# A change to a kernel

A Trainium2 kernel in raw Bass. Each change is traced through the code before it is run; then its result is given, and at the end why.

## The inputs

From the reference program:

~~~python
kernel_name = 'mk_xattn_ffn_d1_seqx_r4_45e52d'
~~~

The reference program's inputs, by name, type and shape:

~~~text
x: float32 [16, 112, 1024]
ctx_4096: float32 [16, 375, 1024]
L0_xattn_wq: float32 [1024, 1024]
L0_xattn_wk: float32 [256, 1024]
L0_xattn_wv: float32 [256, 1024]
L0_xattn_wo: float32 [1024, 1024]
L0_xattn_ln_w: float32 [1024]
L0_ffn_weight: float32 [1024, 1024]
L0_ffn_bias: float32 [1024]
L0_ffn_gate_w: float32 [8, 1024]
L0_ffn_in_channel_scale: float32 [8, 1024]
L0_ffn_out_channel_scale: float32 [8, 1024]
~~~

## The kernel

This version passes the check below. Parts that the changes do not touch are left out, as marked.

~~~python
from contextlib import ExitStack
import numpy as np
import concourse.bass as bass
from concourse import mybir
F32 = mybir.dt.float32
F32R = mybir.dt.float32r
ALU = mybir.AluOpType
ACT = mybir.ActivationFunctionType
AX = mybir.AxisListType.X
P = 128
B, Q, D = 16, 112, 1024
K, KP = 375, 376
NH, NG, HD = 32, 8, 32
REP = NH // NG
NC = D // P
KC = 3
KCS = K // KC
# ... lines 18 to 21 left out
NE = 8
EPS = 1e-5
SCALE = float(HD) ** -0.5
VW = 2 * HD + 2
TT = 128
NT = T // TT
HALF = D // 2
NDB = B - 2
EROWS = 72
def f(ap):
    return ap.bitcast(F32)
def ctx_view(spare):
    return spare[:, 0:NC * KP].rearrange("p (c k) -> p c k", c=NC)
def phase_queries(nc, x, wq_t, ln_w, wkv_t, ctx_t, q_scr, ident, kv_hi, kv_lo, spare, c_in):
    with ExitStack() as ctx:
        sb = lambda n, s, d=F32: ctx.enter_context(nc.sbuf_tensor(n, s, d))
        sem = lambda n: ctx.enter_context(nc.semaphore(n))
        w_raw = sb("q_w_raw", [P, 2, D])
        raw = [w_raw[:, 0, :], w_raw[:, 1, :], spare[:, 0:D], spare[:, D:2 * D]]
# ... lines 41 to 44 left out
        x_n = sb("q_x_n", [Q, 2, D])
        stats = sb("q_stats", [Q, 2, 12])
        mv = sb("q_mv", [Q, 2, 2])
        rstd = sb("q_rstd", [Q, 2, 1])
# ... lines 49 to 54 left out
        xp = ctx.enter_context(nc.psum_tensor("q_xp", [P, 2, 512], F32))
# ... lines 56 to 64 left out
        xn_ready = sem("q_xn_ready")
        xp_ready = sem("q_xp_ready")
        xhi_ready = sem("q_xhi_ready")
        xlo_ready = sem("q_xlo_ready")
# ... lines 69 to 78 left out
        with nc.Block() as block:
# ... lines 80 to 130 left out
            def _(dve):
# ... lines 132 to 155 left out
                def split_x(b):
                    grp, t0 = b // GB, (b % GB) * Q
                    dve.wait_ge(xhi_ready, b + 1)
                    dst = xt_lo[grp % 2][:, :, t0:t0 + Q].rearrange("p (k c) t -> p k c t", k=2)
                    hi = f(xt_hi[grp % 2][:, :, t0:t0 + Q]).rearrange("p (k c) t -> p k c t", k=2)
                    src = xp[:, :, 0:4 * Q].rearrange("p k (c t) -> p k c t", c=4)
                    dve.tensor_tensor(dst, src, hi, ALU.subtract).then_inc(xlo_ready, 1)
# ... lines 163 to 191 left out
            def _(act):
                def split_w(i):
                    act.wait_ge(w_in[i % 4], 16 * (i // 4 + 1))
                    if i < NC:
                        act.activation(w_hi[:, i, :], raw[i % 4], ACT.Copy, scale=lnw[:, i:i + 1]).then_inc(whi_ready, 1)
                    else:
                        act.copy(kv_hi[:, kv_piece(i - NC), :],
                                 raw[i % 4].rearrange("p (c h) -> p c h", c=2)).then_inc(whi_ready, 1)
                def split_x(b):
                    grp, t0 = b // GB, (b % GB) * Q
                    act.wait_ge(xp_ready, b + 1)
                    if grp >= 2:
                        act.wait_ge(q_mm, NG * (grp - 1))
                    dst = xt_hi[grp % 2][:, :, t0:t0 + Q].rearrange("p (k c) t -> p k c t", k=2)
                    src = xp[:, :, 0:4 * Q].rearrange("p k (c t) -> p k c t", c=4)
                    act.copy(dst, src).then_inc(xhi_ready, 1)
# ... lines 208 to 212 left out
                for kind, i in steps():
                    if kind == "x":
                        split_x(i)
                    elif kind == "q":
# ... lines 217 to 219 left out
                        act.copy(q_hi[i % 4][:], qp[i % 4][:, 0:QG]).then_inc(qhi_ready, 1)
# ... lines 221 to 223 left out
            def _(pe):
                for kind, i in [("x", b) for b in range(GB)] + steps():
                    if kind == "x":
                        pe.wait_ge(xn_ready, i + 1)
                        if i >= 1:
                            pe.wait_ge(xlo_ready, i)
                        for c in range(NC):
                            mm = pe.transpose(xp[:, c // 4, (c % 4) * Q:(c % 4 + 1) * Q],
                                              x_n[:, i % 2, c * P:(c + 1) * P], ident[0:Q, 0:Q])
                        mm.then_inc(xp_ready, 1)
                    elif kind == "q":
                        grp, g = i // NG, i % NG
                        if g == 0:
                            pe.wait_ge(xlo_ready, GB * (grp + 1))
                        if i >= 4:
                            pe.wait_ge(qlo_ready, i - 3)
                        for c in range(NC):
# ... lines 241 to 247 left out
                            mm = pe.matmul(out, wl, xh, start=False, stop=(c == NC - 1))
                        mm.then_inc(q_mm, 1)
def tile_views(spare):
    return [spare[:, i * D:(i + 1) * D].rearrange("p (c t) -> p c t", c=NC) for i in range(3)]
def load_attention(sp, views, o_scr, r_scr, t0, at_in, reps=range(REP)):
    a, b, r1 = views
    for r in reps:
        rows = slice(HD * r, HD * r + HD)
        sp.dma_start(a[rows, :, :], o_scr[0:HD, :, r, bass.ds(t0, TT)]).then_inc(at_in, 16)
        sp.dma_start(b[rows, :, :], o_scr[HD:2 * HD, :, r, bass.ds(t0, TT)]).then_inc(at_in, 16)
        sp.dma_start(r1[rows, :, :], r_scr[:, :, r, bass.ds(t0, TT)].broadcast_to([HD, NC, TT])).then_inc(at_in, 16)
# ... lines 259 to 261 left out
def phase_attention(nc, ctx_t, q_scr, o_scr, ident, w_hi, w_lo, wo_raw, spare, c_in, wo_t, r_scr, w_in, at_in):
    with ExitStack() as ctx:
        sb = lambda n, s, d=F32: ctx.enter_context(nc.sbuf_tensor(n, s, d))
        ps = lambda n, s: ctx.enter_context(nc.psum_tensor(n, s, F32))
        sem = lambda n: ctx.enter_context(nc.semaphore(n))
# ... lines 267 to 299 left out
        neg_ready = sem("a_neg_ready")
# ... lines 301 to 310 left out
        den_in = sem("a_den_in")
        den_rec = sem("a_den_rec")
# ... lines 313 to 317 left out
        def schedule(eng, emit):
            for n in range(-3, PEEL):
                emit(n, n, n % 2, 0)
            with eng.Fori(PEEL // 2, PEEL // 2 + LOOPS) as j:
                emit(None, 2 * j, 0, j)
                emit(None, 2 * j + 1, 1, j)
            for n in range(PEEL + 2 * LOOPS, B):
                emit(n, n, n % 2, 0)
        def on(static, ahead):
            return static is None or 0 <= static + ahead < B
# ... lines 328 to 350 left out
        NDEN = NDB * Q // 4
        den = spare[:, 2 * D:2 * D + NDEN]
        o_tok = o_scr.rearrange("v g r b q -> v g r (b q)")
        with nc.Block() as block:
            @block.sync
            def _(sp):
                def prefetch(s, g):
# ... lines 358 to 360 left out
                    if s == B - 2 and g == 1:
                        for i in range(2):
                            sp.wait_ge(o_out[i], 16 * NDB * NG // 2)
                        sp.dma_start(den, denominators(o_tok, 2 * HD, 0, NDB)).then_inc(den_in, 16)
                    if s == B - 2 and g == 5:
                        sp.wait_ge(den_rec, 1)
                        sp.dma_start(denominators(r_scr, 0, 0, NDB), den).then_inc(r_out, 16)
# ... lines 368 to 391 left out
                def emit(s, n, par, j):
                    for g in range(NG):
                        if g >= 2 and on(s, 0):
                            sp.wait_ge(o_ready, NG * n + g - 1)
                            store_o(n, g - 2)
                        if g < 2 and on(s, -1):
                            sp.wait_ge(o_ready, NG * n + g - 1)
                            store_o(n - 1, NG - 2 + g)
                        if g == 0 and on(s, 1):
                            if on(s, -1):
                                sp.wait_ge(b_mm, NG * n)
                            load_q(n + 1, 1 - par, 1)
                            sp.wait_ge(k_lo_ready, 2 * (n + 1) + 2)
                            stack_k(1 - par, 1)
                        if g == 2 and on(s, 3) and s != -3:
                            sp.wait_ge(c_hi_ready, 4 * (n + 3))
                            sp.wait_ge(c_lo_ready, 4 * (n + 3))
                            sp.dma_start(c_raw, ctx_t[n + 3]).then_inc(c_in, 16)
                        if g == 1 and on(s, 0):
                            sp.wait_ge(t_ready, 2 * (n + 1))
                            shift(par, 1)
                        if g == 4 and on(s, 2):
                            if on(s, 0):
                                sp.wait_ge(b_mm, NG * n + 4)
                            load_q(n + 2, par, 0)
                            sp.wait_ge(k_lo_ready, 2 * (n + 2) + 1)
                            stack_k(par, 0)
                        if g == 6 and on(s, 1):
                            sp.wait_ge(t_ready, 2 * (n + 1) + 1)
                            shift(1 - par, 0)
                        prefetch(s, g)
                schedule(sp, emit)
# ... lines 424 to 429 left out
            def _(pe):
                def scores_rows(s, b, par, jj, g, p):
# ... lines 432 to 436 left out
                    elif g > 0:
                        pe.wait_ge(a_max, 2 * g + p - 1)
                    for i in range(2):
                        r = 2 * p + i
                        mm = pe.matmul(row_banks(s, p)[0:Q, i, 0:KP], q_st[par][0:96, g, r * Q:(r + 1) * Q],
                                       k_st[par][0:96, g, :], start=True, stop=True)
                    mm.then_inc(a_mm, 1)
                def scores_cols(s, b, par, g):
# ... lines 445 to 450 left out
                    for c in range(KC):
                        mm = pe.matmul(b_ps[0:KCS, c, 0:REP * Q], k_st[par][:, g, c * KCS:(c + 1) * KCS],
                                       q_st[par][:, g, :], start=True, stop=True)
                    mm.then_inc(b_mm, 1)
                def pv(s, b, par, g):
# ... lines 456 to 460 left out
                    for c in range(KC):
                        w = v_st[par][:, c, g, :]
                        pe.matmul(o_ps[0:VW, 0:REP * Q], w, p_hi[g % 2][:, c, :], start=(c == 0), stop=False)
                        mm = pe.matmul(o_ps[0:VW, 0:REP * Q], w, p_lo[g % 2][:, c, :], start=False, stop=(c == KC - 1))
                    mm.then_inc(pv_mm, 1)
                def max_turn(s, b, h, bank):
                    pe.wait_ge(neg_ready, 2 * b + h + 1)
                    pe.transpose(bank[0:32, 0:Q], neg_max[:, h, :], ident[0:Q, 0:Q]).then_inc(t_mm, 1)
                def v_part(s, n, par, job, part):
# ... lines 470 to 472 left out
                    if part == 0:
                        if job == 0 and s == 0:
                            pe.wait_ge(k_lo_ready, 2 * (n + 1) + 1)
                        elif job == 0 and s != -2:
# ... lines 477 to 481 left out
                        elif job == 2:
                            pe.wait_ge(t_ready, 2 * n + 2)
                    cpar = 0 if s == -2 else 1 - par
                    for st in range(8 * part, 8 * part + 8):
# ... lines 486 to 490 left out
                        mm = pe.matmul(v_bank(par, job)[0:KCS, 0:NG * HD], a, w, start=(st == 0), stop=(st == 23))
                    if part == 2:
                        mm.then_inc(v_mm, 1)
                def k_part(s, n, par, job, part):
                    if not on(s, 2):
                        return
                    if part == 0 and job == 0:
                        if on(s, 0):
                            pe.wait_ge(t_ready, 2 * n + 2)
                        elif s == -1:
# ... lines 501 to 506 left out
                    for st in range(8 * part, 8 * part + 8):
# ... lines 508 to 512 left out
                        mm = pe.matmul(k_bank(par, job)[:, 0:KP], w, a, start=(st == 0), stop=(st == 23))
                    if part == 2:
                        mm.then_inc(k_mm, 1)
# ... lines 516 to 520 left out
                def emit(s, n, par, j):
                    if s == -1:
                        pe.wait_ge(ones_ready, 4)
                    for g in range(NG):
                        if on(s, 1) and not on(s, 0):
                            scores_rows(None if s is None else s + 1, n + 1, 1 - par, pair(s, par, j, 1), g, 0)
                        if g == 1 and on(s, 0):
                            pe.wait_ge(k_lo_ready, 2 * (n + 2) if on(s, 1) else 2 * B)
                            pe.wait_ge(t_ready, 2 * n + 1)
                            max_turn(s, n, 1, ring[1 - par])
                        if g == 6 and on(s, 1):
                            pe.wait_ge(v_lo_ready, KC if s == -1 else KC * (n + 1) + 2)
                            max_turn(s, n + 1, 0, ring[par])
                        if on(s, 0):
                            scores_cols(s, n, par, g)
                            if on(s, 1) and g != 2:
                                scores_rows(None if s is None else s + 1, n + 1, 1 - par, pair(s, par, j, 1), g, 0)
                        if g >= 2 and on(s, 0):
                            pv(s, n, par, g - 2)
                        if g < 2 and on(s, -1):
                            pv(None if s is None else s - 1, n - 1, 1 - par, NG - 2 + g)
                        if on(s, 0) and on(s, 1) and g == 2:
                            scores_rows(None if s is None else s + 1, n + 1, 1 - par, pair(s, par, j, 1), g, 0)
                        kv_piece(s, n, par, 2 * g)
                        if on(s, 1):
                            scores_rows(None if s is None else s + 1, n + 1, 1 - par, pair(s, par, j, 1), g, 1)
                        kv_piece(s, n, par, 2 * g + 1)
                schedule(pe, emit)
# ... lines 549 to 551 left out
            def _(dve):
                for i in range(2):
                    dve.memset(f(v_st[i][:, :, :, 2 * HD:VW]), 1.0).then_inc(ones_ready, 1)
                def row_maxima(s, b, g, p):
                    dve.wait_ge(a_mm, 16 * b + 2 * g + p + 1)
                    dve.tensor_reduce(row_max[:, g // 4, (g % 4) * 4 + 2 * p:(g % 4) * 4 + 2 * p + 2],
                                      row_banks(s, p)[0:Q, 0:2, 0:K], AX, ALU.max).then_inc(a_max, 1)
                def negate(s, b, h):
# ... lines 560 to 562 left out
                    dve.tensor_scalar(neg_max[:, h, 0:16].bitcast(F32R), row_max[:, h, :], -1.0, None, ALU.mult).then_inc(neg_step, 1)
                    dve.wait_ge(neg_step, 2 * b + h + 1)
                    dve.scalar_tensor_tensor(out=neg_max[:, h, 16:32], in0=row_max[:, h, :], scalar=-1.0,
                                             in1=neg_max[:, h, 0:16], op0=ALU.mult, op1=ALU.subtract).then_inc(neg_ready, 1)
# ... lines 567 to 571 left out
                def split_p(s, b, g):
# ... lines 573 to 576 left out
                    if s == B - 1:
# ... lines 578 to 580 left out
                        dve.tensor_tensor(p_lo[g % 2][:], p_f[g % 2][:], f(p_hi[g % 2][:]), ALU.subtract).then_inc(p_lo_ready, 1)
                def split_v(s, n, par, job):
                    b = v_batch(s, n)
                    if b is not None:
# ... lines 585 to 587 left out
                        dve.tensor_tensor(v[:, job, :, HD:2 * HD], src, f(v[:, job, :, 0:HD]),
                                          ALU.subtract).then_inc(v_lo_ready, 1)
                def split_k(b, bank, job):
                    dve.wait_ge(k_hi_ready, 2 * b + job + 1)
                    dve.tensor_tensor(k_lo[:, job, :], bank[:, 0:KP], f(k_hi[:, job, :]),
                                      ALU.subtract).then_inc(k_lo_ready, 1)
                def split_ctx(b, par, h):
                    dve.wait_ge(c_hi_ready, 4 * b + h + 1)
                    cs = slice(2 * h, 2 * h + 2)
                    dve.tensor_tensor(c_lo[par][:, cs, :], c_raw[:, cs, :], f(c_hi[par][:, cs, :]), ALU.subtract).then_inc(c_lo_ready, 1)
                def emit(s, n, par, j):
                    for g in range(NG):
# ... lines 600 to 612 left out
                        if s == B - 2 and g == 4:
                            dve.wait_ge(den_in, 16)
                            dve.reciprocal(den, den).then_inc(den_rec, 1)
# ... lines 616 to 621 left out
                        if on(s, 1):
                            row_maxima(None if s is None else s + 1, n + 1, g, 1)
                            if g == 3:
                                negate(None if s is None else s + 1, n + 1, 0)
                            if g == 7:
                                negate(None if s is None else s + 1, n + 1, 1)
# ... lines 628 to 635 left out
                schedule(dve, emit)
            @block.gpsimd
            def _(pool):
                for i in range(2):
                    pool.memset(f(k_st[i][96:98, :, :]), 1.0).then_inc(ones_ready, 1)
                def emit(s, n, par, j):
                    for g in range(NG):
                        if on(s, 0) and s != B - 1:
                            pool.wait_ge(p_hi_ready, NG * n + g + 1)
                            pool.tensor_tensor(p_lo[g % 2][:], p_f[g % 2][:], f(p_hi[g % 2][:]), ALU.subtract).then_inc(p_lo_ready, 1)
                schedule(pool, emit)
            @block.scalar
            def _(act):
                def exponentials(s, b, g):
# ... lines 650 to 652 left out
                    act.activation(p_f[g % 2][:], b_ps[0:KCS, :, 0:REP * Q], ACT.Exp, scale=SCALE).then_inc(exp_ready, 1)
                def take_o(s, b, g):
# ... lines 655 to 657 left out
                    act.copy(o_sb[g % 2][:], o_ps[0:VW, 0:REP * Q]).then_inc(o_ready, 1)
                def take_v(s, n, par, job):
                    b = v_batch(s, n)
                    if b is not None:
# ... lines 662 to 665 left out
                        act.copy(v_st[0 if s == -2 else 1 - par][:, job, :, 0:HD], src).then_inc(v_hi_ready, 1)
                def take_k(s, b, par, jj, job):
# ... lines 668 to 670 left out
                    act.copy(k_hi[:, job, :], k_bank(par, job)[:, 0:KP]).then_inc(k_hi_ready, 1)
                def split_ctx(s, b, par, h):
# ... lines 673 to 676 left out
                    act.copy(c_hi[par][:, cs, :], c_raw[:, cs, :]).then_inc(c_hi_ready, 1)
                def emit(s, n, par, j):
                    ahead = lambda k: None if s is None else s + k
                    for g in range(NG):
                        if on(s, 0):
                            exponentials(s, n, g)
                        if g >= 2 and on(s, 0):
                            take_o(s, n, g - 2)
                        if g < 2 and on(s, -1):
                            take_o(ahead(-1), n - 1, NG - 2 + g)
                        if g in (1, 4, 6):
                            take_v(s, n, par, (1, 4, 6).index(g))
                        if g in (3, 7) and on(s, 2):
                            take_k(ahead(2), n + 2, par, pair(s, par, j, 3), (3, 7).index(g))
                        for q, k in ctx_splits(s, g):
                            split_ctx(ahead(k), n + k, (par + k) % 2, q)
                schedule(act, emit)
                take_o(B - 1, B - 1, NG - 2)
                take_o(B - 1, B - 1, NG - 1)
def phase_output(nc, x, wf_t, bias, gate_t, in_scale, out_scale, o_scr, r_scr, out, ident, wo_raw, spare,
                 w_in, at_in):
    with ExitStack() as ctx:
        sb = lambda n, s, d=F32: ctx.enter_context(nc.sbuf_tensor(n, s, d))
        ps = lambda n, s: ctx.enter_context(nc.psum_tensor(n, s, F32))
        sem = lambda n: ctx.enter_context(nc.semaphore(n))
        two = range(2)
        wo_hi = sb("o_wo_hi", [P, NC, D], F32R)
# ... lines 704 to 709 stand in the diff
        a_first, b_t, r_t = tile_views(spare)
        a_t = [a_first, sb("o_a_t1", [P, NC, TT])]
        den = sb("o_den_last", [P, (B - NDB) * Q // 4])
        a_hi = [sb(f"o_a_hi{i}", [P, NC, TT], F32R) for i in two]
        a_lo = [sb(f"o_a_lo{i}", [P, NC, TT], F32R) for i in two]
        x_in = [sb(f"o_x_in{i}", [TT, D]) for i in two]
# ... lines 716 to 734 stand in the diff
        rden = sb("o_rden", [TT, 1])
        route = sb("o_route", [TT, EROWS])
        route_t = sb("o_route_t", [EROWS, TT], F32R)
        w_ps = ps("o_w_ps", [P, 2, HALF])
        x_ps = ps("o_x_ps", [P, 2, HALF])
        f_ps = ps("o_f_ps", [P, 2, HALF])
        o_ps = ps("o_o_ps", [P, HALF])
# ... lines 742 to 748 stand in the diff
        scales_in = [sem(f"o_scales_in{i}") for i in two]
        xin = [sem(f"o_xin{i}") for i in two]
        out_done = sem("o_out_done")
        wf_v = wf_t.rearrange("(c p) h -> c p h", p=P)
        PEEL, LOOPS = 3, 5
        def schedule(eng, emit, first=-1):
            for n in range(first, PEEL):
                emit(n, n, n % 2)
            with eng.Fori(PEEL // 2, PEEL // 2 + LOOPS) as j:
                emit(None, 2 * j + 1, 1)
                emit(None, 2 * j + 2, 0)
            for n in range(PEEL + 2 * LOOPS, NT + 2):
                emit(n, n, n % 2)
        def on(static, ahead):
            return static is None or 0 <= static + ahead < NT
        def past(static, ahead, least):
            return static is None or static + ahead >= least
        def slot(static, n, par, ahead):
            return (static + ahead) // 2 if static is not None else None
        chunks = lambda ap: ap.rearrange("p k (c t) -> p (k c) t", c=NC // 2)
        with nc.Block() as block:
            @block.sync
            def _(sp):
                sp.dma_start(gate[:], gate_t).then_inc(S["small_in"], 16)
                sp.dma_start(bias_b[:], bias.rearrange("(a d) -> a d", a=1).broadcast_to([P, D])).then_inc(S["small_in"], 16)
                def load_wf(c):
                    sp.wait_ge(S["w_lo_ready"], c + 1)
                    sp.dma_start(raw[c], wf_v[c]).then_inc(w_in[c], 16)
                def load_scales(i, src):
                    if i == 0:
                        sp.wait_ge(S["zero_ready"], 1)
                    else:
                        sp.wait_ge(S["scale_ready"], 1)
                    for r in range(3):
                        sp.dma_start(s_raw[32 * r:32 * r + NE, :], src).then_inc(scales_in[i], 16)
                def emit(s, n, par):
                    if on(s, 1):
                        if past(s, 0, 0):
                            sp.wait_ge(S["at_ready"], n + 1)
                            sp.sem_inc(S["waited_sp"], 1)
                        if past(s, -1, 0):
                            sp.wait_ge(S["alo_ready"], n)
                        t0 = (n + 1) * TT
                        if s != -1:
                            load_attention(sp, (a_t[1 - par], b_t, r_t), o_scr, r_scr, t0, at_in)
                        if past(s, -1, 0):
                            sp.wait_ge(S["x1_ready"], 2 * n)
# ... lines 796 to 812 stand in the diff
                pool.wait_ge(S["small_in"], 2 * 16)
                def emit(s, n, par):
                    if on(s, 1) and s != -1:
                        pool.wait_ge(S["ahi_ready"], n + 2)
                        if past(s, 0, 1):
                            pool.wait_ge(S["w_mm"], 2 * n)
                        pool.tensor_tensor(a_lo[1 - par][:], a_t[1 - par][:], f(a_hi[1 - par][:]),
                                           ALU.subtract).then_inc(S["alo_ready"], 1)
                    if on(s, 0):
                        pool.wait_ge(S["var_ready"], n + 1)
                        pool.tensor_tensor(rstd[:], var[:], half_pow[:], ALU.pow).then_inc(S["rstd_ready"], 1)
                    if on(s, -2):
# ... lines 825 to 839 stand in the diff
                schedule(pool, emit)
                pool.wait_ge(out_done, 16 * NT)
            @block.tensor
            def _(pe):
                def wo_chunk(par, c, h):
                    hs = slice(HALF * h, HALF * (h + 1))
                    pe.matmul(w_ps[:, h, :], a_hi[par][:, c, :], wo_hi[:, c, hs], start=(c == 0), stop=False)
                    pe.matmul(w_ps[:, h, :], a_hi[par][:, c, :], wo_lo[:, c, hs], start=False, stop=False)
                    return pe.matmul(w_ps[:, h, :], a_lo[par][:, c, :], wo_hi[:, c, hs], start=False, stop=(c == NC - 1))
                def wo(s, n, par, h, between=None):
                    if h == 0:
                        pe.wait_ge(S["alo_ready"], n + 1)
                    if past(s, 0, 1):
                        pe.wait_ge(S["x1_ready"], 2 * n - 1 + h)
                    for c in range(NC):
                        if c == NC // 2 and between:
                            between()
                        mm = wo_chunk(par, c, h)
                    mm.then_inc(S["w_mm"], 1)
                def wo_first():
                    pe.wait_ge(S["alo_ready"], 1)
                    for c in range(NC):
                        pe.wait_ge(S["w_lo_ready"], c + 1)
                        for h in range(2):
                            mm = wo_chunk(0, c, h)
                            if c == NC - 1:
                                mm.then_inc(S["w_mm"], 1)
                def turn_routes(s, m):
                    pe.wait_ge(S["route_ready"], m + 1)
                    pe.transpose(s_ps[0:EROWS, 0:TT], route[:], ident[:]).then_inc(S["rt_mm"], 1)
                def scale_in(s, m):
                    pe.wait_ge(S["rt_ready"], m + 1)
                    pe.wait_ge(S["xt_ready"], m + 1)
                    for c in range(NC):
                        mm = pe.matmul(x_ps[:, c // 4, (c % 4) * TT:(c % 4 + 1) * TT], s_in[:, c * P:(c + 1) * P],
                                       route_t[:], start=True, stop=True)
                    mm.then_inc(S["is_mm"], 1)
                def scale_out(s, m, h):
                    if not (h == 0 and s is not None and s == 2):
                        pe.wait_ge(S["osc_ready"], 2 * m + h)
                    pe.matmul(o_ps[:], route_t[:], s_out[:, HALF * h:HALF * (h + 1)], start=True, stop=True).then_inc(S["os_mm"], 1)
                def turn_x(s, m):
                    pe.wait_ge(S["xn_ready"], m + 1)
                    if s is None or s >= 2:
                        pe.wait_ge(S["xs_ready"], m)
                    for c in range(NC):
# ... lines 886 to 896 stand in the diff
                        pe.wait_ge(S["xslo_ready"], m + 1)
                    if s is None or s > 2:
                        pe.wait_ge(S["y_ready"], 2 * m - 1 + h)
                    hs = slice(HALF * h, HALF * (h + 1))
                    for c in range(NC):
                        if c == NC // 2 and between:
                            between()
                        if s == 2 and h == 0:
                            pe.wait_ge(S["sign_ready"], c + 1)
                        pe.matmul(f_ps[:, h, :], xs_hi[:, c, :], sign[:, c, hs], start=(c == 0), stop=False)
                        mm = pe.matmul(f_ps[:, h, :], xs_lo[:, c, :], sign[:, c, hs], start=False, stop=(c == NC - 1))
                    mm.then_inc(S["f_mm"], 1)
# ... lines 909 to 915 stand in the diff
                    if s == 0:
                        wo_first()
                    elif on(s, 0):
                        wo(s, n, par, 0, routes)
                    elif routes:
                        routes()
                    if on(s, -2):
                        if s == 2:
                            pe.wait_ge(S["scale_ready"], 2)
                        scale_in(s, n - 2)
                        scale_out(s, n - 2, 0)
                    if on(s, 0) and s != 0:
                        wo(s, n, par, 1)
                    if on(s, -1):
                        turn_x(s, n - 1)
                    if on(s, -2):
                        scale_out(s, n - 2, 1)
                        ffn(s, n - 2, 0)
                    if on(s, -1):
                        logits(s, n - 1, 1 - par)
                    if on(s, -2):
                        ffn(s, n - 2, 1, turned)
                    elif turned:
                        turned()
                pe.wait_ge(S["small_in"], 2 * 16)
                schedule(pe, emit)
            @block.scalar
            def _(act):
                def signs(half):
                    for c in range(4 * half, 4 * half + 4):
                        act.wait_ge(w_in[c], 32)
                        act.activation(sign[:, c, :], raw[c], ACT.Sign).then_inc(S["sign_ready"], 1)
                def emit(s, n, par):
                    if on(s, 1):
                        act.wait_ge(S["at_ready"], n + 2)
                        if past(s, 0, 1):
                            act.wait_ge(S["w_mm"], 2 * n)
                            act.wait_ge(S["alo_ready"], n)
                        act.copy(a_hi[1 - par][:], a_t[1 - par][:]).then_inc(S["ahi_ready"], 1)
                    if s == 1:
                        act.wait_ge(S["sign_ready"], NC)
                    if on(s, -2):
                        act.wait_ge(S["os_mm"], 2 * (n - 2) + 1)
                        if past(s, -2, 1):
                            act.wait_ge(S["y_ready"], 2 * (n - 2))
                        act.copy(osc[:, 0:HALF], o_ps[:]).then_inc(S["osc_ready"], 1)
                        act.wait_ge(S["xs_ready"], n - 1)
                        if past(s, -2, 1):
                            act.wait_ge(S["f_mm"], 2 * (n - 2))
# ... lines 965 to 985 stand in the diff
                signs(0)
                act.wait_ge(scales_in[1], 3 * 16)
                act.copy(s_out[:], s_raw).then_inc(S["scale_hi"], 1)
                signs(1)
                schedule(act, emit, 1)
            @block.vector
            def _(dve):
                def split_scales(i):
                    st = (s_in, s_out)[i]
                    dve.wait_ge(S["scale_hi"], i + 1)
                    dve.tensor_tensor(st[64:EROWS, :], s_raw[64:EROWS, :], f(st[64:EROWS, :]), ALU.subtract).then_inc(S["scale_ready"], 1)
                def combine(s, m, par):
                    dve.wait_ge(at_in, 3 * REP * 16 * (m + 1))
                    dve.tensor_tensor(a_t[par][:], a_t[par][:], b_t[:], ALU.add).then_inc(S["sum_ready"], 1)
                def normalise_a(s, m, par):
                    dve.wait_ge(S["sum_ready"], m + 1)
                    dve.tensor_tensor(a_t[par][:], a_t[par][:], r_t[:], ALU.mult).then_inc(S["at_ready"], 1)
                def add_x(s, m, par, jj, h):
                    hs = slice(HALF * h, HALF * (h + 1))
                    dve.wait_ge(S["w_mm"], 2 * m + h + 1)
                    if h == 0:
# ... lines 1007 to 1010 left out
                        if past(s, 0, 2):
                            dve.wait_ge(S["x1b_ready"], m - 1)
                    dve.tensor_tensor(x1[par][:, hs], w_ps[:, h, :], x_in[par][:, hs], ALU.add).then_inc(S["x1_ready"], 1)
                def normalise(s, m, par):
                    if past(s, 0, 1):
                        dve.wait_ge(S["xt_mm"], m)
                    for h in range(2):
                        dve.wait_ge(S["x1_ready"], 2 * m + h + 1)
                        dve.bn_stats(stats[:, 6 * h:6 * h + 6], x1[par][:, HALF * h:HALF * (h + 1)]).then_inc(S["stat_step"], 1)
                    dve.wait_ge(S["stat_step"], 3 * m + 2)
                    dve.sem_inc(S["waited_dve"], 1)
# ... lines 1022 to 1029 stand in the diff
                        dve.wait_ge(S["sign_ready"], NC)
                    if past(s, -2, 1):
                        dve.wait_ge(S["xslo_ready"], m)
                    dve.tensor_tensor(xs[:], chunks(x_ps[:]), x_t[par][:], ALU.mult).then_inc(S["xs_ready"], 1)
                    dve.wait_ge(S["xshi_ready"], m + 1)
                    dve.tensor_tensor(xs_lo[:], xs[:], f(xs_hi[:]), ALU.subtract).then_inc(S["xslo_ready"], 1)
                def scale_y(s, m, h):
# ... lines 1037 to 1048 stand in the diff
                    for k in (0, 64):
                        dve.tensor_scalar(route[:, k:k + NE].bitcast(F32R), ex[:], rden[:], None, ALU.mult).then_inc(S["route_hi"], 1)
                    dve.wait_ge(S["route_hi"], 2 * m + 2)
                    dve.scalar_tensor_tensor(out=route[:, 32:32 + NE], in0=ex[:], scalar=rden[:],
                                             in1=route[:, 0:NE], op0=ALU.mult, op1=ALU.subtract).then_inc(S["route_ready"], 1)
                def emit(s, n, par):
                    if on(s, 1):
                        combine(s, n + 1, 1 - par)
                    if on(s, -2):
                        dve.wait_ge(S["rt_mm"], n - 1)
                        dve.tensor_copy(route_t[:], s_ps[0:EROWS, 0:TT]).then_inc(S["rt_ready"], 1)
                    if on(s, 1):
                        normalise_a(s, n + 1, 1 - par)
                    if on(s, 0):
                        jj = None if s is not None else (8 * n + 16 if par == 0 else 8 * n + 8)
                        add_x(s, n, par, jj, 0)
                    if on(s, -2):
                        scale_x(s, n - 2, par)
# ... lines 1067 to 1072 stand in the diff
                        routing(s, n - 1)
                    if on(s, -2):
                        scale_y(s, n - 2, 1)
                emit(-1, -1, 1)
                dve.memset(half_pow[:], -0.5).then_inc(S["const_ready"], 1)
                dve.memset(route[:], 0.0).then_inc(S["const_ready"], 1)
                for c in range(NC):
                    dve.wait_ge(S["w_hi_ready"], c + 1)
                    dve.tensor_tensor(wo_lo[:, c, :], raw[c], f(wo_hi[:, c, :]), ALU.subtract).then_inc(S["w_lo_ready"], 1)
                    if c == 0:
                        dve.wait_ge(S["ahi_ready"], 1)
# ... lines 1084 to 1092 stand in the diff
def build(nc, x, ctx_t, wq_t, wkv_t, wo_t, ln_w, wf_t, bias, gate_t, in_scale, out_scale, out):
    q_scr = nc.dram_tensor("q_scratch", (2, HD, B, NG, REP, Q), F32).ap()
    o_scr = nc.dram_tensor("o_scratch", (VW, NG, REP, B, Q), F32).ap()
    r_scr = nc.dram_tensor("r_scratch", (1, NG, REP, T), F32).ap()
    with ExitStack() as ctx:
        ident = ctx.enter_context(nc.sbuf_tensor("ident", [P, P], F32))
        zeroed = ctx.enter_context(nc.semaphore("ident_zeroed"))
        with nc.Block() as block:
            @block.gpsimd
            def _(pool):
                pool.memset(ident[:], 0.0).then_inc(zeroed, 1)
                pool.wait_ge(zeroed, 1)
                pool.affine_select(out=ident[:], in_=ident[:], compare_op=ALU.not_equal, fill=1.0, base=0,
# ... lines 1106 to 1110 left out
        wo_raw = nc.alloc_sbuf_tensor_at("wo_raw", [P, NC, D], F32, offset=kv_at)
        spare = ctx.enter_context(nc.sbuf_tensor("spare", [P, 3 * D], F32))
# ... lines 1113 to 1115 left out
        phase_queries(nc, x, wq_t, ln_w, wkv_t, ctx_t, q_scr, ident, kv_hi, kv_lo, spare, c_in)
        phase_attention(nc, ctx_t, q_scr, o_scr, ident, kv_hi, kv_lo, wo_raw, spare, c_in, wo_t, r_scr, w_in, at_in)
        phase_output(nc, x.rearrange("b q d -> (b q) d"), wf_t, bias, gate_t, in_scale, out_scale,
                     o_scr.rearrange("v g r b q -> v g r (b q)"), r_scr, out, ident, wo_raw, spare, w_in, at_in)
def kernel(x, ctx_4096, L0_xattn_wq, L0_xattn_wk, L0_xattn_wv, L0_xattn_wo, L0_xattn_ln_w, L0_ffn_weight,
# ... lines 1121 to 1127 left out
    arrays = {
# ... lines 1129 to 1135 left out
        "bias": lay(L0_ffn_bias),
        "gate_t": lay(np.asarray(L0_ffn_gate_w).T.reshape(NC, P, NE).transpose(1, 0, 2)),
        "in_scale": lay(L0_ffn_in_channel_scale),
        "out_scale": lay(L0_ffn_out_channel_scale),
# ... lines 1140 to 1143 left out
    out = nc.dram_tensor("out", (T, D), F32, kind="ExternalOutput").ap()
    build(nc, *args, out)
    got = run_bass_kernel_spmd(nc, [{f"in_{n}": a for n, a in arrays.items()}], core_ids=[0])
    return got.results[0]["out"].reshape(B, Q, D)
~~~

## The check

Each version is built for the chip and then run in the instruction-level simulator with its race detector on. The run must end, and the outputs must be finite and agree with the reference within bounds. A version can fail by a data race, a semaphore race, a deadlock, NaN or inf, wrong values, a read of memory that it has not written, or a refusal by the build. The simulator fills memory that was never written with NaN and refuses most reads of bytes that still belong to an earlier tile.

## Change 1, to the kernel above

~~~diff
--- before.py
+++ after.py
@@ -704,6 +704,7 @@
         wo_lo = sb("o_wo_lo", [P, NC, D], F32R)
         sign = sb("o_sign", [P, NC, D], F32R)
         gate = sb("o_gate", [P, NC, NE])
+        gate_hl = sb("o_gate_hl", [P, NC, 2 * NE], F32R)
         s_in = sb("o_s_in", [EROWS, D], F32R)
         s_out = sb("o_s_out", [EROWS, D], F32R)
         bias_b = sb("o_bias", [P, D])
@@ -716,19 +717,22 @@
         x1 = [sb(f"o_x1{i}", [TT, D]) for i in two]
         s_raw = x1[1][0:EROWS, :]
         raw = [wo_raw[:, c, :] for c in range(NC)]
-        x1b = raw[0:2]
-        x_n = sb("o_x_n", [TT, D])
+        x1b = raw[1:3]
+        x_n = raw[0]
+        x_hi = sb("o_x_hi", [P, NC, TT], F32R)
+        x_lo = sb("o_x_lo", [P, NC, TT], F32R)
         x_t = [raw[i].rearrange("p (c t) -> p c t", c=NC) for i in (5, 6)]
         xs = raw[4].rearrange("p (c t) -> p c t", c=NC)
         xs_hi = sb("o_xs_hi", [P, NC, TT], F32R)
         xs_lo = sb("o_xs_lo", [P, NC, TT], F32R)
-        osc, y, y_out = raw[7], raw[2], raw[3]
+        osc, y = raw[7], raw[3]
         stats = sb("o_stats", [TT, 12])
         mv = sb("o_mv", [TT, 2])
         var = sb("o_var", [TT, 1])
         rstd = sb("o_rstd", [TT, 1])
         half_pow = sb("o_half_pow", [TT, 1])
-        lg_t = sb("o_lg_t", [NE, TT])
+        lg_t = sb("o_lg_t", [2 * NE, TT])
+        lg = sb("o_lg", [TT, NE])
         neg = sb("o_neg", [TT, 1])
         ex = sb("o_ex", [TT, NE])
         esum = sb("o_esum", [TT, 1])
@@ -742,7 +746,7 @@
         s_ps = ps("o_s_ps", [P, HALF])
         names = """w_hi_ready w_lo_ready neg_w_ready sign_ready small_in zero_ready scale_hi scale_ready
             sum_ready den_in den_rec r_out at_ready ahi_ready alo_ready w_mm x1_ready stat_step var_ready rstd_ready
-            xn_ready x1b_ready xt_mm xt_ready lg_mm lg_ready lt_mm neg_ready ex_ready rden_ready route_hi
+            xn_ready x1b_ready gate_hi gate_ready xt_mm xhi_ready xlo_ready xt_ready lgsum_ready lg_mm lg_ready lt_mm neg_ready ex_ready rden_ready route_hi
             route_ready rt_mm rt_ready is_mm xs_ready xshi_ready xslo_ready os_mm osc_ready f_mm y_ready
             yout_ready const_ready waited_sp waited_pe waited_dve""".split()
         S = {k: sem("o_" + k) for k in names}
@@ -796,17 +800,18 @@
                         sp.dma_start(x_in[1 - par][:], x[bass.ds(t0, TT), :]).then_inc(xin[1 - par], 16)
                 emit(-1, -1, 1)
                 sp.dma_start(den[:], denominators(o_scr, 2 * HD, NDB, B)).then_inc(S["den_in"], 16)
+                emit(0, 0, 0)
                 load_scales(0, in_scale)
-                emit(0, 0, 0)
                 for c in range(NC):
                     load_wf(c)
-                    if c == 5:
-                        load_scales(1, out_scale)
-                    if c == 7:
+                    if c == 4:
                         sp.wait_ge(S["den_rec"], 1)
                         sp.dma_start(denominators(r_scr, 0, NDB, B), den[:]).then_inc(S["r_out"], 16)
+                    if c == 6:
+                        load_scales(1, out_scale)
+                emit(1, 1, 1)
                 sp.wait_ge(S["r_out"], 16)
-                schedule(sp, emit, 1)
+                schedule(sp, emit, 2)
             @block.gpsimd
             def _(pool):
                 pool.wait_ge(S["const_ready"], 1)
@@ -825,15 +830,13 @@
                         for h in range(2):
                             hs = slice(HALF * h, HALF * (h + 1))
                             pool.wait_ge(S["y_ready"], 2 * (n - 2) + h + 1)
-                            if h == 0 and past(s, -2, 1):
-                                pool.wait_ge(out_done, 16 * (n - 2))
-                            pool.tensor_tensor(y_out[:, hs], y[:, hs], x1b[par][:, hs], ALU.add).then_inc(S["yout_ready"], 1)
+                            pool.tensor_tensor(y[:, hs], y[:, hs], x1b[par][:, hs], ALU.add).then_inc(S["yout_ready"], 1)
                         pool.wait_ge(S["yout_ready"], 2 * (n - 1))
-                        pool.dma_start(out[bass.ds((n - 2) * TT, TT), :], y_out[:]).then_inc(out_done, 16)
+                        pool.dma_start(out[bass.ds((n - 2) * TT, TT), :], y).then_inc(out_done, 16)
                     if on(s, 0):
                         pool.wait_ge(S["x1_ready"], 2 * n + 2)
                         if s == 0:
-                            pool.wait_ge(S["sign_ready"], 2)
+                            pool.wait_ge(S["sign_ready"], 3)
                         if past(s, 0, 2):
                             pool.wait_ge(S["yout_ready"], 2 * (n - 1))
                         pool.tensor_tensor(x1b[par][:], x1[par][:], bias_b[:], ALU.add).then_inc(S["x1b_ready"], 1)
@@ -886,11 +889,14 @@
                         mm = pe.transpose(x_ps[:, c // 4, (c % 4) * TT:(c % 4 + 1) * TT], x_n[:, c * P:(c + 1) * P], ident[:])
                     mm.then_inc(S["xt_mm"], 1)
                 def logits(s, m, par):
-                    pe.wait_ge(S["xt_ready"], m + 1)
+                    pe.wait_ge(S["xlo_ready"], m + 1)
+                    if s == 1:
+                        pe.wait_ge(S["gate_ready"], 1)
                     if s is None or s >= 2:
                         pe.wait_ge(S["rt_ready"], m)
                     for c in range(NC):
-                        mm = pe.matmul(s_ps[0:NE, 0:TT], gate[:, c, :], x_t[par][:, c, :], start=(c == 0), stop=(c == NC - 1))
+                        pe.matmul(s_ps[0:2 * NE, 0:TT], gate_hl[:, c, :], x_hi[:, c, :], start=(c == 0), stop=False)
+                        mm = pe.matmul(s_ps[0:2 * NE, 0:TT], gate_hl[:, c, :], x_lo[:, c, :], start=False, stop=(c == NC - 1))
                     mm.then_inc(S["lg_mm"], 1)
                 def ffn(s, m, h, between=None):
                     if h == 0:
@@ -909,7 +915,7 @@
                 def turn_logits(s, m):
                     pe.wait_ge(S["lg_ready"], m + 1)
                     pe.sem_inc(S["waited_pe"], 1)
-                    pe.transpose(s_ps[0:TT, 0:NE], lg_t[:], ident[0:NE, 0:NE]).then_inc(S["lt_mm"], 1)
+                    pe.transpose(s_ps[0:TT, 0:2 * NE], lg_t[:], ident[0:2 * NE, 0:2 * NE]).then_inc(S["lt_mm"], 1)
                 def emit(s, n, par):
                     routes = (lambda: turn_routes(s, n - 2)) if on(s, -2) else None
                     turned = (lambda: turn_logits(s, n - 1)) if on(s, -1) else None
@@ -965,21 +971,28 @@
                         act.copy(xs_hi[:], xs[:]).then_inc(S["xshi_ready"], 1)
                     if on(s, -1):
                         act.wait_ge(S["xt_mm"], n)
+                        if past(s, -1, 1):
+                            act.wait_ge(S["lg_mm"], n - 1)
                         act.copy(x_t[1 - par][:], chunks(x_ps[:])).then_inc(S["xt_ready"], 1)
+                        act.wait_ge(S["xt_ready"], n)
+                        act.copy(x_hi[:], x_t[1 - par]).then_inc(S["xhi_ready"], 1)
                     if on(s, -2):
                         act.wait_ge(S["os_mm"], 2 * (n - 2) + 2)
                         act.copy(osc[:, HALF:D], o_ps[:]).then_inc(S["osc_ready"], 1)
                     if on(s, -1):
                         act.wait_ge(S["lg_mm"], n)
-                        act.copy(lg_t[:], s_ps[0:NE, 0:TT]).then_inc(S["lg_ready"], 1)
+                        act.copy(lg_t[:], s_ps[0:2 * NE, 0:TT]).then_inc(S["lg_ready"], 1)
                         act.wait_ge(S["neg_ready"], n)
-                        act.activation(ex[:], s_ps[0:TT, 0:NE], ACT.Exp, bias=neg[:], accum_out=esum[:]).then_inc(S["ex_ready"], 1)
+                        act.activation(ex[:], lg[:], ACT.Exp, bias=neg[:], accum_out=esum[:]).then_inc(S["ex_ready"], 1)
                 for c in range(NC):
                     act.wait_ge(w_in[c], 16)
                     act.copy(wo_hi[:, c, :], raw[c]).then_inc(S["w_hi_ready"], 1)
                     if c == 1:
                         emit(-1, -1, 1)
-                    if c == 4:
+                    if c == 3:
+                        act.wait_ge(S["small_in"], 2 * 16)
+                        act.copy(gate_hl[:, :, 0:NE], gate[:]).then_inc(S["gate_hi"], 1)
+                    if c == 5:
                         act.wait_ge(scales_in[0], 3 * 16)
                         act.copy(s_in[:], s_raw).then_inc(S["scale_hi"], 1)
                 emit(0, 0, 0)
@@ -1022,8 +1035,15 @@
                     dve.bn_aggr(mv[:], stats[:]).then_inc(S["stat_step"], 1)
                     dve.wait_ge(S["stat_step"], 3 * m + 3)
                     dve.tensor_scalar(var[:], mv[:, 1:2], 1.0, EPS, ALU.mult, ALU.add).then_inc(S["var_ready"], 1)
+                    if on(s, -1):
+                        split_x(m - 1, 1 - par)
                     dve.wait_ge(S["rstd_ready"], m + 1)
-                    dve.tensor_scalar(x_n[:], x1[par][:], mv[:, 0:1], rstd[:], ALU.subtract, ALU.mult).then_inc(S["xn_ready"], 1)
+                    if s == 0:
+                        dve.wait_ge(S["sign_ready"], 1)
+                    dve.tensor_scalar(x_n, x1[par][:], mv[:, 0:1], rstd[:], ALU.subtract, ALU.mult).then_inc(S["xn_ready"], 1)
+                def split_x(m, par):
+                    dve.wait_ge(S["xhi_ready"], m + 1)
+                    dve.tensor_tensor(x_lo[:], x_t[par], f(x_hi[:]), ALU.subtract).then_inc(S["xlo_ready"], 1)
                 def scale_x(s, m, par):
                     dve.wait_ge(S["is_mm"], m + 1)
                     if s == 2:
@@ -1037,12 +1057,17 @@
                     hs = slice(HALF * h, HALF * (h + 1))
                     dve.wait_ge(S["f_mm"], 2 * m + h + 1)
                     dve.wait_ge(S["osc_ready"], 2 * m + h + 1)
-                    if past(s, -2, 1):
-                        dve.wait_ge(S["yout_ready"], 2 * m - 1 + h)
+                    if h == 0 and past(s, -2, 1):
+                        dve.wait_ge(out_done, 16 * m)
                     dve.tensor_tensor(y[:, hs], f_ps[:, h, :], osc[:, hs], ALU.mult).then_inc(S["y_ready"], 1)
                 def routing(s, m):
                     dve.wait_ge(S["lt_mm"], m + 1)
-                    dve.tensor_reduce(neg[:], s_ps[0:TT, 0:NE], AX, ALU.max, negate=True).then_inc(S["neg_ready"], 1)
+                    if past(s, -1, 1):
+                        dve.wait_ge(S["ex_ready"], m)
+                    dve.tensor_reduce(lg[:], s_ps[0:TT, 0:2 * NE].rearrange("t (k e) -> t e k", k=2), AX,
+                                      ALU.add).then_inc(S["lgsum_ready"], 1)
+                    dve.wait_ge(S["lgsum_ready"], m + 1)
+                    dve.tensor_reduce(neg[:], lg[:], AX, ALU.max, negate=True).then_inc(S["neg_ready"], 1)
                     dve.wait_ge(S["ex_ready"], m + 1)
                     dve.reciprocal(rden[:], esum[:]).then_inc(S["rden_ready"], 1)
                     dve.wait_ge(S["rden_ready"], m + 1)
@@ -1067,6 +1092,8 @@
                     if on(s, 0):
                         add_x(s, n, par, jj, 1)
                         normalise(s, n, par)
+                    elif on(s, -1):
+                        split_x(n - 1, 1 - par)
                     if on(s, -2):
                         scale_y(s, n - 2, 0)
                     if on(s, -1):
@@ -1084,9 +1111,13 @@
                         dve.tensor_tensor(a_lo[0][:], a_t[0], f(a_hi[0][:]), ALU.subtract).then_inc(S["alo_ready"], 1)
                         dve.memset(s_raw, 0.0).then_inc(S["zero_ready"], 1)
                     if c == 4:
+                        dve.wait_ge(S["den_in"], 16)
+                        dve.reciprocal(den[:], den[:]).then_inc(S["den_rec"], 1)
+                        dve.wait_ge(S["gate_hi"], 1)
+                        dve.tensor_tensor(gate_hl[:, :, NE:2 * NE], gate[:], f(gate_hl[:, :, 0:NE]),
+                                          ALU.subtract).then_inc(S["gate_ready"], 1)
+                    if c == 5:
                         split_scales(0)
-                dve.wait_ge(S["den_in"], 16)
-                dve.reciprocal(den[:], den[:]).then_inc(S["den_rec"], 1)
                 emit(0, 0, 0)
                 split_scales(1)
                 schedule(dve, emit, 1)
~~~

### Trace

1. The hunks, in order.
- Allocations: `gate_hl` [P,8,16] F32R, `x_hi`/`x_lo` [P,8,128] F32R and `lg` [TT,8] are added, and `lg_t` grows to 16 rows. `x1b` becomes `raw[1:3]` and `x_n` becomes `raw[0]`. `y` becomes `raw[3]`, and `y_out` is gone.
- Names: `gate_hi gate_ready xhi_ready xlo_ready lgsum_ready`.
- SP: `emit(0)` goes before `load_scales(0)`; the denominator store goes to c==4 and `load_scales(1)` to c==6; `emit(1)` goes before the `r_out` wait; the schedule starts at 2.
- Pool: the sum is made in `y` in place, the DMA reads `y`, the `out_done` wait is gone, and `sign_ready` is awaited at 3.
- PE: `logits` takes 16 F32R matmuls into `s_ps[0:16]`; `turn_logits` is 16 wide.
- ACT: `x_hi` copy, `lg_mm` wait, Exp from `lg`, gate copy at c==3, `s_in` at c==5.
- DVE: `split_x`, `x_n` wait, `scale_y` wait on `out_done`, two-step routing, reciprocal and gate split at c==4, `split_scales(0)` at c==5.

2. Space, in bytes per partition. `wo_hi`, `wo_lo`, `sign` take 98304; `gate` 256, `gate_hl` 512; `s_in`, `s_out` 8192; `bias_b` 4096; `o_a_t1` 4096; `den` 2·112/4·4 = 224; `a_hi`, `a_lo` 16384; `x_in` 8192; `x1` 8192; `x_hi`, `x_lo` 8192; `xs_hi`, `xs_lo` 8192. This makes 164832. The small ones are 48+8+4+4+4, `lg_t` 512, `lg` 32, 4+32+4+4, `route` 288 and `route_t` 512, so 166288. Outside are `ident` 512, `wo_raw` 32768 and `spare` 12288, giving 211856. The Trainium skill (SBUF) gives 224 − 16 = 208 KiB, or 212992. About 1136 bytes remain, enough for rounding a dozen small tiles to 32 bytes. The lines around `kv_at` are left out; `wo_raw` is placed at that offset, over storage already held. The sum fits, narrowly.

3. PSUM: `w_ps` 2, `x_ps` 2, `f_ps` 2, `o_ps` 1 and `s_ps` 1 make 8 banks, unchanged. The logits output is 16 partitions × 128 fp32, inside one bank.

4. Start-up: can the new order deadlock? SP `emit(0)` waits `at_ready` 1, which DVE gives in `emit(-1)`; its other waits need `past(0,-1,0)`, false. `load_scales(0)` waits `zero_ready`, given in DVE's c==0 after `ahi_ready` 1 (ACT, after c==1). Beyond that, DVE c==0 needs only `w_hi_ready` 1. SP then loads c 0..4 on `w_lo_ready` 1..5 and waits `den_rec`. DVE at c==4 waits `den_in`, whose DMA was issued earlier, and increments `den_rec`, then waits `gate_hi`. ACT gives that at c==3 after `small_in` 32, queued first on SP. ACT c==5 waits `scales_in[0]` 48, already issued. DVE c==5 splits and gives `scale_ready` 1. SP c==6 waits exactly that. No cycle.

5. SP `emit(1)` before `r_out`: does it read unwritten `r_scr`? It loads tile 2, tokens 256..383. The late denominators start at token 14·112 = 1568, which is in tile 12. `emit(1)` waits `at_ready` 2, `alo_ready` 1 and `x1_ready` 2, none of which needs `r_out`. `schedule(sp, emit, 2)` continues with 2, so no tile is loaded twice. Closed.

6. Aliases on `raw`. `x_n` = `raw[0]`: first written in `normalise(0)` after `sign_ready` 1. Sign 0 waited `w_in[0]` 32, so the load and the read are over. ACT reaches `signs(0)` after `emit(0)`, whose only wait is `at_ready` 2, given by DVE before `normalise`. Later writes follow `dve.wait_ge(S["xt_mm"], m)`.
`x1b` = `raw[1]`, `raw[2]`: Pool waits `sign_ready` 3 at s==0, covering c = 0,1,2. `raw[3]`: first `y` at s==2 comes after `scale_x` waited `sign_ready` NC on the same engine. Closed.

7. In-place `y`: can DVE overwrite it under the output DMA? `scale_y(m,0)` waits `out_done` 16·m. For m=1 that is 16, tile 0 landed; in the loop n=3 gives m=1; the last is m=13, 208. DMA m cannot start before y(m), so two DMAs never share the count in flight. Half 1 of tile m comes later on DVE; Pool's work on half 0 touches disjoint columns. Pool reads each half after its `y_ready` and DMAs after `yout_ready` 2(m+1). The dropped `yout_ready` wait is implied by `out_done`. Pool needs nothing of DVE's next trip to issue DMA m−1, so there is no hang.

8. `x_hi` and `x_lo` are single. For tile m = n−1 ACT waits `xt_mm` n and, from n=2, `lg_mm` n−1 = m, meaning logits(m−1) finished reading both. Then `xt_ready` n orders ACT's read after its own write. DVE `split_x(m)` waits `xhi_ready` m+1, so its write of `x_lo` inherits the `lg_mm` wait. PE waits `xlo_ready` m+1, which implies `x_hi`. First tile: n=1, no `lg_mm` wait, nothing earlier. Middle n=6: `lg_mm` 5, `xhi_ready` 6. Last n=14: `on(s,0)` is false and the `elif` calls `split_x(13, 1)`, matching ACT's `x_t[1 - par]`.

9. `x_t` reuse: at n=3 ACT overwrites `x_t[0]` of tile 0. It has waited `xs_ready` 2 and `lg_mm` 2, so `scale_x(0)` and `split_x(0)` are over. Closed.

10. Does `split_x` inside `normalise` close a cycle? DVE at n needs ACT's `x_hi(n−1)`. ACT needs `at_ready` n+2, `os_mm` and `xs_ready` n−1, all from DVE's earlier work in the trip or PE, then `xt_mm` n. PE reaches `turn_x(n−1)` after `wo(n,1)`, which waits `x1_ready` 2n, tile n−1; and `xn_ready` n, the prior trip. `lg_mm` n−1 is PE's prior trip. Neither ACT nor PE waits for `rstd_ready` or `xn_ready` n+1 there. No cycle.

11. Logits arithmetic: rows 0..7 hold gate_hi·(x_hi+x_lo), rows 8..15 gate_lo·(x_hi+x_lo). After the transpose, "t (k e) -> t e k" with k=2 adds column e to 8+e. Correct. All four operands are written as F32R by ACT or DVE. Start at c==0 clears the bits, and stop is on the last `x_lo` matmul.

12. `s_ps` and `lg` order. `lg_t` is copied after `lg_mm`; the transpose waits `lg_ready`; DVE waits `lt_mm`. The Trainium skill (VectorE) warns that a read after write on one engine needs a semaphore; `lgsum_ready` m+1 stands between the two reduces. ACT reads `lg` after `neg_ready`. The next `lg` write waits `ex_ready` m. Routes overwrite `s_ps` only after `route_ready`, later than the sum. `lg_t` reuse follows `neg_ready`, hence `lt_mm`. Closed.

13. Gate: ACT writes columns 0..7, DVE 8..15 after `gate_hi`, and PE waits `gate_ready` at s==1, the first logits. Scale buffers: `load_scales(1)` waits `scale_ready` 1, after ACT's copy and DVE's split. Closed.

14. Weighing: no race, cycle or unwritten read was found. The riskiest access is the in-place `y` under the output DMA, closed by `dve.wait_ge(out_done, 16 * m)`. Next is the single `x_hi`, closed by ACT's `lg_mm` wait. The residual risk is the margin near 1 KiB in SBUF. The forecast is a pass.

Verdict before the run: it passes the check (chance of passing: 88 in 100).

### Result

The version passed the check.

## Why change 1 passed

A near version failed with a data race:

~~~text
PsumBankConflict: PSUM bank conflict (core 0): DVE READ(o_x_ps) and the earlier Activation READ(o_x_ps) both use PSUM bank 2, partitions 0-31, and nothing orders them: the earlier instruction is Activation instruction #484 and engine DVE is only synchronized with Activation instructions through #483.
Prior Instruction I-8172 : ACT TensorCopy out=[dt.float32@wo_raw_70_set+5120:[[8192, 128], [1, 1024]]] in=[dt.float32@o_x_ps_set:[[1024, 128], [1, 1024]]]  update:S[o_xt_ready]++1
[cut]
~~~

From that version to this one:

~~~diff
--- before.py
+++ after.py
@@ -874,5 +874,4 @@
                     pe.wait_ge(S["rt_ready"], m + 1)
                     pe.wait_ge(S["xt_ready"], m + 1)
-                    pe.wait_ge(S["xlo_ready"], m + 1)
                     for c in range(NC):
                         mm = pe.matmul(x_ps[:, c // 4, (c % 4) * TT:(c % 4 + 1) * TT], s_in[:, c * P:(c + 1) * P],
@@ -975,6 +974,7 @@
                         if past(s, -1, 1):
                             act.wait_ge(S["lg_mm"], n - 1)
-                        act.copy(x_hi[:], chunks(x_ps[:])).then_inc(S["xhi_ready"], 1)
                         act.copy(x_t[1 - par][:], chunks(x_ps[:])).then_inc(S["xt_ready"], 1)
+                        act.wait_ge(S["xt_ready"], n)
+                        act.copy(x_hi[:], x_t[1 - par]).then_inc(S["xhi_ready"], 1)
                     if on(s, -2):
                         act.wait_ge(S["os_mm"], 2 * (n - 2) + 2)
@@ -1037,12 +1037,12 @@
                     dve.tensor_scalar(var[:], mv[:, 1:2], 1.0, EPS, ALU.mult, ALU.add).then_inc(S["var_ready"], 1)
                     if on(s, -1):
-                        split_x(m - 1)
+                        split_x(m - 1, 1 - par)
                     dve.wait_ge(S["rstd_ready"], m + 1)
                     if s == 0:
                         dve.wait_ge(S["sign_ready"], 1)
                     dve.tensor_scalar(x_n, x1[par][:], mv[:, 0:1], rstd[:], ALU.subtract, ALU.mult).then_inc(S["xn_ready"], 1)
-                def split_x(m):
+                def split_x(m, par):
                     dve.wait_ge(S["xhi_ready"], m + 1)
-                    dve.tensor_tensor(x_lo[:], chunks(x_ps[:]), f(x_hi[:]), ALU.subtract).then_inc(S["xlo_ready"], 1)
+                    dve.tensor_tensor(x_lo[:], x_t[par], f(x_hi[:]), ALU.subtract).then_inc(S["xlo_ready"], 1)
                 def scale_x(s, m, par):
                     dve.wait_ge(S["is_mm"], m + 1)
@@ -1094,5 +1094,5 @@
                         normalise(s, n, par)
                     elif on(s, -1):
-                        split_x(n - 1)
+                        split_x(n - 1, 1 - par)
                     if on(s, -2):
                         scale_y(s, n - 2, 0)
~~~

The easiest place to break is the new hi/lo split of the transposed `x`. It needs two ACT results and one DVE result from data in `o_x_ps`.

In the near version ACT first copied `x_hi` from `chunks(x_ps[:])` and raised `xhi_ready`. It then read the same banks again for `x_t`. DVE's `split_x` waited only for `xhi_ready` and also read `x_ps`. The message fits: the earlier read is Activation #484, a TensorCopy into `wo_raw` at +5120, which is 5 × 1024, so `raw[5]`, the first `x_t`. DVE is synchronized only through #483, likely the `x_hi` copy. The DVE read is likely `split_x`, since the message is cut before its line.

The rule is in the message, and the Trainium skill (PSUM) agrees: two engines on one bank and quadrant collide, even read against read.

The passing version makes one ACT read of `x_ps` per tile, then `act.wait_ge(S["xt_ready"], n)`, then `act.copy(x_hi[:], x_t[1 - par])`. DVE subtracts from `x_t[par]` in SBUF, so `split_x` touches no PSUM. `scale_in` can therefore drop the `xlo_ready` wait: `xt_ready` alone covers the only remaining read before its overwrite. DVE's later `x_ps` read in `scale_x` waits `is_mm`, which follows that `xt_ready` wait.

On a chip. No chip run of this version is shown, and a pass in the simulator leaves that open.

The trace in hindsight. The forecast was right. Step 8 came nearest to the decisive place: it quoted the `xt_ready` wait between the two copies and the `xhi_ready` wait before `split_x`. It took them as SBUF ordering only. No step asked whether ACT and DVE could read the `x_ps` banks together, and step 3 merely counted banks, so the real risk was closed without being named. Step 14 put the in-place `y` first instead.

The byte sum recounts to 211856, leaving about 1 KiB.

Step 2 leaned on left-out lines for `kv_at` and on a guess about the storage beneath `wo_raw`. The pass settles that the build has room, and that the checker found no cycle in the start-up order of step 4.

To carry over. When a change adds a second consumer of a PSUM tile on another engine, check for each access to that bank by the first engine, reads included, that the semaphore the consumer awaits follows it or that it waits for the consumer, or that the consumer reads an SBUF copy instead.
